# Self-attention, cross-attention and a quantised gated feed-forward over 32 sequences

A Trainium2 kernel in raw Bass, and a series of changes to it. Each change is traced through the code, then its result is given.

The kernel handles 32 sequences as 16 groups of two and runs windowed self-attention, attention over a context and a gated feed-forward block on each group. `run_bodies` gives every engine the same list `STEPS`, in which a lag sets the group a step works on, so one body overlaps steps of several groups. Queries and keys are split into three bf16 parts, which DMAs from the sync engine copy into the first 48 rows of the stacks `s_q`, `s_k`, `c_q` and `c_k`; the tensor engine multiplies these for the scores. Most SBUF buffers have two halves chosen by `g.b`, and the PSUM banks are handed between engines mainly through `filled` and `taken`. Most other ordering comes from counting semaphores such as `s_hi`, `s_lo` and `s_stacked`, which are never reset and are compared with values computed from the group number.

## The inputs

The reference program's inputs, by name, type and shape:

~~~text
x: float32 [32, 128, 128]
ctx_1024: float32 [32, 128, 128]
L0_attn_gamma: float32 [128]
L0_attn_beta: float32 [128]
L0_attn_W_qkv: float32 [384, 128]
L0_attn_W_out: float32 [128, 128]
L0_ffn_w_gate: float32 [512, 128]
L0_ffn_w_up: float32 [512, 128]
L0_ffn_w_down: float32 [128, 512]
~~~

## The kernel

This version passes the check below. Parts that the changes do not touch are left out, as marked.

~~~python
import struct
from contextlib import ExitStack
import concourse.bass as bass
from concourse import mybir
F32 = mybir.dt.float32
BF16 = mybir.dt.bfloat16
ALU = mybir.AluOpType
ACT = mybir.ActivationFunctionType
AX = mybir.AxisListType
B, S, D = 32, 128, 128
H = 16
HD = D // H
FF = 512
FC = FF // 128
WINDOW = 32
EPS = 1e-5
SCALE = float(HD) ** -0.5
MASKED = -1e30
ROUND = 1.5 * 2.0**23
T = 2
NG = B // T
NT = T * S
HPC = 4
CH = H // HPC
CPG = T * CH
PARTS = 3
DATA_ROWS = 6 * HD
MAX_ROW = DATA_ROWS
ROWS = 64
RING = 4
SLOT_Q = [(0, 0), (1, 0), (2, 0), (3, 1), (4, 1), (5, 2)]
SLOT_K = [(0, 0), (1, 1), (2, 2), (3, 0), (4, 1), (5, 0)]
ONE_PAIR = struct.unpack("f", struct.pack("I", 0x3F803F80))[0]
LOADS = len(SLOT_K) + len(SLOT_Q)
FIRST_HALF = {
    0: ([("zT", 0, -1)], [("sP", 0, 1), ("sbase", 0, 0)]),
    1: ([("cmT", 1, 3), ("sadd", 0, 1), ("cmax", 1, 3)], [("qk", 0, -1), ("sOT", 1, 1)]),
    2: ([("snorm", 1, 1), ("v", 0, -1)], [("split", 0, -1), ("xqT", 0, 4)]),
    3: ([("sOn", 1, 1)], [("gu", 0, 4)]),
    4: ([("sP", 1, 1)], [("smT", 0, 0), ("fmul", 0, 4), ("sadd", 1, 1), ("smax", 0, 0), ("xload", 0, -2)]),
    5: ([], [("hq", 0, 4), ("xstats", 0, 1)]),
    6: ([("gu", 1, 4), ("cOT", 0, 3)], [("hT", 0, 4), ("cout", 0, 3)]),
    7: ([("fmul", 1, 4)], [("dn", 0, 4), ("hq", 1, 4)])}
SECOND_HALF = {
    0: ([("y", 0, 4)], [("smT", 1, 0), ("smax", 1, 0), ("hT", 1, 4)]),
    1: ([("xctx", 0, 1)], [("qT", 0, 1), ("dn", 1, 4)]),
    2: ([("cOT", 1, 3)], [("y", 1, 4), ("xsplit", 0, 1), ("cout", 1, 3), ("sstats", 0, -2)]),
    3: ([("fstats", 0, 3)], [("xkeep", 0, 1)]),
    4: ([], [("cmT", 0, 2), ("cmax", 0, 2)]),
# ... lines 50 to 52 left out
def order():
    steps = []
    for half, first, second, v, lags in ((FIRST_HALF, "s1", "c2", "cpv", (0, 3)),
                                         (SECOND_HALF, "c1", "s2", "spv", (2, 0))):
        for i in range(CPG):
            steps.append((first, i, lags[0]))
            steps += half[i][0]
            steps.append((second, i, lags[1]))
            steps += half[i][1]
            if i:
                steps.append((v, i - 1, lags[1]))
        steps.append((v, CPG - 1, lags[1]))
    return steps
STEPS = order()
LAGS = [lag for _, _, lag in STEPS]
FIRST, LAST = min(LAGS), NG - 1 + max(LAGS)
LOOP_FROM = max(LAGS) + 2
LOOP_TO = LOOP_FROM + (NG - 1 + min(LAGS) - LOOP_FROM + 1) // 2 * 2
USES = {"zT": ["a"], "qk": ["a"], "v": ["c"], "smT": ["b"], "cmT": ["b"], "sOT": ["b"], "sOn": ["b"], "sP": ["c"],
        "cOT": ["b"], "qT": ["a"], "xqT": ["a"], "gu": ["a", "c"], "hT": ["a"], "dn": ["c"]}
def fills(step, i):
    if step in ("s1", "c1"):
        return [(f"p1{i % 2}", step)]
    if step in ("s2", "c2"):
        return [(f"p2{i % 2}", step), ("ring", step)]
    if step in ("spv", "cpv"):
        return [("pv", step)] if i % CH == 0 else []
    return [(bank, step) for bank in USES.get(step, [])]
# ... lines 81 to 93 left out
TABLE, PER_BODY = ordinals()
class Group:
    def __init__(self, v, ref):
        self.v, self.ref, self.b = v, ref, ref % 2
    def nth(self, bank, key, i):
        return (self.v - self.ref) * PER_BODY[bank] + TABLE[bank, key, i, self.ref]
def wait(eng, sem, value):
    if not isinstance(value, int) or value > 0:
        eng.wait_ge(sem, value)
def run_bodies(eng, step_of):
    def body(n, ref):
        for step, i, lag in STEPS:
            if 0 <= ref - lag < NG and step in step_of:
                step_of[step](Group(n - lag, ref - lag), i)
    for n in range(FIRST, LOOP_FROM):
        body(n, n)
    with eng.Fori(0, (LOOP_TO - LOOP_FROM) // 2) as pair:
        n = pair * 2 + LOOP_FROM
        body(n, LOOP_FROM)
        body(n + 1, LOOP_FROM + 1)
    for n in range(LOOP_TO, LAST + 1):
        body(n, n)
def build(nc, x, ctx_k, ctx_t, gamma, beta, w_qk, w_v, w_o, w_gate, w_up, w_down, out):
    with ExitStack() as stack:
        def sb(name, shape, dt=F32):
            return stack.enter_context(nc.sbuf_tensor(name, shape, dt))
        def sem(name):
            return stack.enter_context(nc.semaphore(name))
        bank = {n: stack.enter_context(nc.psum_tensor(f"bank_{n}", [128, 512], F32))
# ... lines 123 to 171 left out
        c_qn = sb("c_qn", [128, 2, T, D])
        c_kT = sb("c_kT", [128, 2, NT])
        c_kn = sb("c_kn", [128, 2, T, D])
        c_rest = sb("c_rest", [128, 2, 2, NT])
        c_parts = sb("c_parts", [128, 2, 2, PARTS, NT], BF16)
        c_v = sb("c_v", [128, 2, T, H, 32])
        c_q = sb("c_q", [ROWS, 2, H, NT], BF16)
        c_k = sb("c_k", [ROWS, 2, H, NT], BF16)
        c_neg = sb("c_neg", [128, 2, T, H], BF16)
        c_row = sb("c_row", [H, 2, T, S], BF16)
# ... lines 182 to 187 left out
        f_small = sb("f_small", [128, 2, 12, T])
        f_max = sb("f_max", [128, 2, T])
        f_inv = sb("f_inv", [128, 2, T])
        xc = sb("xc", [128, 2, T, D])
        xr = sb("xr", [128, 2, T, D])
        xq = sb("xq", [128, 2, T, D], BF16)
        xqT = sb("xqT", [128, 2, NT], BF16)
        relu = sb("relu", [128, T, FF])
        relu2 = sb("relu2", [128, T, FF])
        hid = sb("hid", [128, T, FF])
        hr = sb("hr", [128, T, FF])
        hq = sb("hq", [128, T, FF], BF16)
        hT = sb("hT", [128, T, FC, 128], BF16)
        h_small = sb("h_small", [128, T, 5])
        y_out = sb("y_out", [128, 2, T, D])
        consts_in = sem("consts_in")
        pool_set = sem("pool_set")
        stacks_set = sem("stacks_set")
        weights = sem("weights")
        weight_sums = sem("weight_sums")
        x_loaded = sem("x_loaded")
        s_stats = sem("s_stats")
        s_scales = sem("s_scales")
        s_lo = sem("s_lo")
        s_based = sem("s_based")
        s_hi = sem("s_hi")
        s_stacked = sem("s_stacked")
        s_mrow = sem("s_mrow")
        s_norm = sem("s_norm")
        c_loaded = sem("c_loaded")
        c_stats = sem("c_stats")
        c_scales = sem("c_scales")
        c_ctx = sem("c_ctx")
        c_kept = sem("c_kept")
        c_hi = sem("c_hi")
        c_lo = sem("c_lo")
        c_stacked = sem("c_stacked")
        c_mrow = sem("c_mrow")
        c_norm = sem("c_norm")
        f_stats = sem("f_stats")
        f_scales = sem("f_scales")
        f_maxed = sem("f_maxed")
        f_square = sem("f_square")
        f_hidden = sem("f_hidden")
        f_quant = sem("f_quant")
        written = sem("written")
        attn = {"s": (s_q, s_k, s_v, s_neg, s_row, s_oT), "c": (c_q, c_k, c_v, c_neg, c_row, c_oT)}
        stacked = {"s": s_stacked, "c": c_stacked}
        mrow = {"s": s_mrow, "c": c_mrow}
        POOL_SET, WEIGHT_STEPS = 15, 15
        def wait_alone(eng, sem_, value):
            if not isinstance(value, int):
                value = eng.to_reg(value)
                eng.wait_ge(pool_set, 1)
            wait(eng, sem_, value)
        x_v = x.rearrange("(g t) s d -> g s t d", t=T)
        out_v = out.rearrange("(g t) s d -> g s t d", t=T)
        ctx_k_v = ctx_k.rearrange("(g t) s d -> g s t d", t=T)
        ctx_t_v = ctx_t.rearrange("p (g n) -> g p n", n=NT)
        block = stack.enter_context(nc.Block())
        N_SSTATS, N_SSCALES, N_SLO = 2 * T, 8 + 2 * T, 2
        N_CSTATS, N_CSCALES, N_CCTX, N_CLO = 2 * T, 3 + T, 4 + T, 2
        N_FSTATS, N_FSCALES, N_FMAX = 2 * T, 13 + 2 * T, 2
        N_HID, N_NORM = 6, 2 * T
        @block.sync
        def _(sp):
            for dst, src in ((wqk[:], w_qk), (wv[:], w_v), (wo[:], w_o), (wraw[:, 0, :], w_gate),
                             (wraw[:, 1, :], w_up), (wraw[:, 2, :], w_down), (gam[:], gamma), (bet[:], beta)):
                sp.dma_start(dst, src).then_inc(consts_in, 16)
            def load_stacks(g, parts, q_stack, k_stack, sem_):
                for side, st, slots in ((0, q_stack, SLOT_Q), (1, k_stack, SLOT_K)):
                    rows = st[:].rearrange("p b h n -> p b (h n)")
                    for slot, part in slots:
                        sp.dma_start(rows[slot * HD:(slot + 1) * HD, g.b, :], parts[:, g.b, side, part, :])\
                            .then_inc(sem_, 16)
            def xload(g, i):
                wait_alone(sp, s_based, g.v - 1)
                wait_alone(sp, x_loaded, 16 * g.v)
                sp.dma_start(x_in[:, g.b, :, :], x_v[g.v]).then_inc(x_loaded, 16)
            def split(g, i):
                wait_alone(sp, s_lo, N_SLO * (g.v + 1))
                if g.ref >= 2:
                    before = Group(g.v - 2, g.ref - 2)
                    wait_alone(sp, filled["p20"], before.nth("p20", "s2", CPG - 2) + 1)
                    wait_alone(sp, filled["p21"], before.nth("p21", "s2", CPG - 1) + 1)
                load_stacks(g, s_parts, s_q, s_k, s_stacked)
            def ctx_load(g, i):
                if g.ref >= 2:
                    wait_alone(sp, c_ctx, N_CCTX * (g.v - 1))
                sp.dma_start(c_kT[:, g.b, :], ctx_t_v[g.v]).then_inc(c_loaded, 16)
                sp.dma_start(c_kn[:, g.b, :, :], ctx_k_v[g.v]).then_inc(c_loaded, 16)
            def xsplit(g, i):
                wait_alone(sp, c_lo, N_CLO * (g.v + 1))
                wait_alone(sp, c_ctx, N_CCTX * (g.v + 1))
                if g.ref >= 2:
                    before = Group(g.v - 2, g.ref - 2)
                    wait_alone(sp, filled["p20"], before.nth("p20", "c2", CPG - 2) + 1)
                    wait_alone(sp, filled["p21"], before.nth("p21", "c2", CPG - 1) + 1)
                load_stacks(g, c_parts, c_q, c_k, c_stacked)
            def max_rows(a, key):
                q_stack, row = attn[a][0], attn[a][4]
                def step(g, t):
                    wait_alone(sp, taken["b"], g.nth("b", key, t) + 1)
                    sp.dma_start(q_stack[MAX_ROW:MAX_ROW + 1, g.b, :, t * S:(t + 1) * S],
                                 row[:, g.b, t, :]).then_inc(mrow[a], 16)
                return step
            def y_store(g, t):
                if t == T - 1:
                    wait_alone(sp, taken["c"], g.nth("c", "dn", t) + 1)
                    sp.dma_start(out_v[g.v], y_out[:, g.b, :, :]).then_inc(written, 16)
            sp.wait_ge(stacks_set, 2)
            sp.wait_ge(pool_set, POOL_SET)
            run_bodies(sp, {"xload": xload, "split": split, "xstats": ctx_load, "xsplit": xsplit, "y": y_store,
                            "smax": max_rows("s", "smT"),
                            "cmax": max_rows("c", "cmT")})
            sp.wait_ge(written, 16 * NG)
        @block.gpsimd
        def _(pool):
            nc.gpsimd.memset(ident[:], 0.0).then_inc(pool_set, 1)
            nc.gpsimd.memset(ident_b[:], 0.0).then_inc(pool_set, 1)
            nc.gpsimd.memset(mask_qk[:], 0.0).then_inc(pool_set, 1)
            nc.gpsimd.memset(mask_kq[:], 0.0).then_inc(pool_set, 1)
            nc.gpsimd.memset(ones[:], 1.0).then_inc(pool_set, 1)
            nc.gpsimd.memset(minus_half[:], -0.5).then_inc(pool_set, 1)
            nc.gpsimd.memset(minus_round[:], -ROUND).then_inc(pool_set, 1)
            pool.wait_ge(pool_set, 7)
            for m in (ident, ident_b):
                nc.gpsimd.affine_select(out=m[:], in_=m[:], compare_op=ALU.not_equal, fill=1.0, base=0,
# ... lines 316 to 323 left out
            pool.wait_ge(pool_set, 13)
            for st, value in ((c_q, 0.0), (c_k, ONE_PAIR)):
                nc.gpsimd.memset(st[32:ROWS].rearrange("p b h n -> p (b h n)").bitcast(F32), value)\
                    .then_inc(pool_set, 1)
            def scalar(t_, g, k, t):
                return t_[:, g.b, k, t:t + 1]
            def norm_scales(g, small, mv, sem_, n, stats, n_stats):
                wait_alone(pool, stats, n_stats * (g.v + 1))
                wait_alone(pool, sem_, n * g.v)
                var, mean = mv[:, g.b, :, 1], mv[:, g.b, :, 0]
                nc.gpsimd.tensor_scalar(small[:, g.b, 0, :], var, 1.0, EPS, ALU.mult, ALU.add).then_inc(sem_, 1)
                nc.gpsimd.tensor_scalar(small[:, g.b, 2, :], mean, -1.0, 0.0, ALU.mult, ALU.add).then_inc(sem_, 1)
                wait_alone(pool, sem_, n * g.v + 1)
                nc.gpsimd.tensor_tensor(small[:, g.b, 1, :], small[:, g.b, 0, :], minus_half[:], ALU.pow)\
                    .then_inc(sem_, 1)
                wait_alone(pool, sem_, n * g.v + 3)
            def sstats(g, i):
                if g.ref >= 2:
                    before = Group(g.v - 2, g.ref - 2)
                    wait_alone(pool, filled["a"], before.nth("a", "zT", 0) + 1)
                    wait_alone(pool, s_based, g.v - 1)
                n, at = N_SSCALES, g.v * N_SSCALES
# ... lines 346 to 357 left out
                for t in range(T):
                    nc.gpsimd.tensor_scalar(z[:, g.b, t, :], x_in[:, g.b, t, :], scalar(s_small, g, 2, t),
                                            scalar(s_small, g, 7, t), ALU.add, ALU.mult).then_inc(s_scales, 1)
                for t in range(T):
                    nc.gpsimd.tensor_scalar(y[:, g.b, t, :], x_in[:, g.b, t, :], scalar(s_small, g, 2, t),
                                            scalar(s_small, g, 1, t), ALU.add, ALU.mult).then_inc(s_scales, 1)
            def sbase(g, i):
                wait_alone(pool, s_scales, N_SSCALES * (g.v + 1))
                if g.ref >= 2:
                    wait_alone(pool, taken["c"], Group(g.v - 2, g.ref - 2).nth("c", "sP", T - 1) + 1)
                nc.gpsimd.tensor_tensor(base[:, g.b], x_in[:, g.b], y[:, g.b], ALU.add).then_inc(s_based, 1)
            def xctx(g, i):
                if g.ref >= 2:
                    before = Group(g.v - 2, g.ref - 2)
                    wait_alone(pool, ring_used, before.nth("ring", "c2", CPG - 1) + 1)
                    wait_alone(pool, c_stacked, 16 * LOADS * (g.v - 1))
                wait_alone(pool, c_loaded, 32 * (g.v + 1))
                cat = g.v * N_CCTX
                wait_alone(pool, c_ctx, cat)
                kT, rest, parts = c_kT[:, g.b], c_rest[:, g.b, 1], c_parts[:, g.b, 1]
                nc.gpsimd.tensor_scalar(parts[:, 0, :], kT, 1.0, 0.0, ALU.mult, ALU.add).then_inc(c_ctx, 1)
                wait_alone(pool, c_ctx, cat + 1)
                nc.gpsimd.tensor_tensor(rest, kT, parts[:, 0, :], ALU.subtract).then_inc(c_ctx, 1)
                wait_alone(pool, c_ctx, cat + 2)
                nc.gpsimd.tensor_scalar(parts[:, 1, :], rest, 1.0, 0.0, ALU.mult, ALU.add).then_inc(c_ctx, 1)
                wait_alone(pool, c_ctx, cat + 3)
                nc.gpsimd.tensor_tensor(parts[:, 2, :], rest, parts[:, 1, :], ALU.subtract).then_inc(c_ctx, 1)
                for t in range(T):
                    nc.gpsimd.tensor_scalar(c_v[:, g.b, t, :, 0:HD],
                                            c_kn[:, g.b, t, :].rearrange("p (h d) -> p h d", h=H),
                                            1.0, 0.0, ALU.mult, ALU.add).then_inc(c_ctx, 1)
            def xstats(g, i):
                n = N_CSCALES
                if g.ref >= 2:
                    wait_alone(pool, filled["a"], Group(g.v - 2, g.ref - 2).nth("a", "qT", 0) + 1)
                norm_scales(g, c_small, c_mv, c_scales, n, c_stats, N_CSTATS)
                for t in range(T):
# ... lines 395 to 398 left out
            def xkeep(g, i):
                wait_alone(pool, taken["c"], g.nth("c", "sP", T - 1) + 1)
                wait_alone(pool, c_norm, N_NORM * (g.v - 1))
                nc.gpsimd.tensor_scalar(x1c[:, g.b], x1[:, g.b], 1.0, 0.0, ALU.mult, ALU.add).then_inc(c_kept, 1)
            def fstats(g, i):
                n = N_FSCALES
                if g.ref >= 2:
                    before = Group(g.v - 2, g.ref - 2)
                    wait_alone(pool, filled["a"], before.nth("a", "xqT", 0) + 1)
                    wait_alone(pool, f_hidden, T * N_HID * (g.v - 1))
                    wait_alone(pool, taken["c"], before.nth("c", "dn", T - 1) + 1)
                norm_scales(g, f_small, f_mv, f_scales, n, f_stats, N_FSTATS)
                for t in range(T):
                    nc.gpsimd.tensor_scalar(xc[:, g.b, t, :], x2[:, g.b, t, :], scalar(f_small, g, 2, t), 1.0,
                                            ALU.add, ALU.mult).then_inc(f_scales, 1)
            def fmax(g, i):
                at, sm = g.v * N_FSCALES, f_small[:, g.b]
                wait_alone(pool, f_maxed, N_FMAX * g.v + 1)
                nc.gpsimd.tensor_tensor(sm[:, 3, :], sm[:, 1, :], f_max[:, g.b], ALU.mult).then_inc(f_scales, 1)
                wait_alone(pool, f_scales, at + 4 + T)
                nc.gpsimd.tensor_scalar(sm[:, 4, :], sm[:, 3, :], EPS, 3e38, ALU.max, ALU.min).then_inc(f_scales, 1)
# ... lines 420 to 442 left out
                    .then_inc(f_scales, 1)
            pool.wait_ge(weights, 6)
            run_bodies(pool, {"sstats": sstats, "sbase": sbase, "xctx": xctx, "xstats": xstats, "xkeep": xkeep,
                              "fstats": fstats, "fmax": fmax, "finv": finv})
        @block.scalar
        def _(act):
            act.wait_ge(consts_in, 16 * 8)
            def xn_turn(g, i):
                act.wait_ge(filled["a"], g.nth("a", "zT", 0) + 1)
                if g.ref >= 2:
                    act.wait_ge(filled["c"], Group(g.v - 2, g.ref - 2).nth("c", "v", 0) + 1)
                nc.scalar.activation(xnT[:, g.b, :], bank["a"][:, 0:NT], ACT.Identity, bias=bet[:, 0:1],
                                     scale=gam[:, 0:1]).then_inc(taken["a"], 1)
            def qk_high(g, i):
                act.wait_ge(filled["a"], g.nth("a", "qk", 0) + 1)
                wait(act, s_stacked, 16 * LOADS * (g.v - 1))
                nc.scalar.copy(s_parts[:, g.b, :, 0, :], bank["a"][:].rearrange("p (s n) -> p s n", s=2)).then_inc(s_hi, 1)
            def v_take(g, i):
                act.wait_ge(filled["c"], g.nth("c", "v", 0) + 1)
                act.wait_ge(weights, 6)
                if g.ref >= 2:
                    act.wait_ge(ring_used, Group(g.v - 2, g.ref - 2).nth("ring", "s2", CPG - 1) + 1)
                nc.scalar.copy(s_v[:, g.b, :, :, 0:HD].rearrange("p t h d -> p (t h) d"),
                               bank["c"][:, 0:NT].rearrange("p (a d) -> p a d", d=HD)).then_inc(taken["c"], 1)
            def q_high(g, i):
                act.wait_ge(filled["a"], g.nth("a", "qT", 0) + 1)
                wait(act, c_stacked, 16 * LOADS * (g.v - 1))
                nc.scalar.copy(c_parts[:, g.b, 0, 0, :], bank["a"][:, 0:NT]).then_inc(c_hi, 1)
            def exps(key):
                def step(g, i):
                    name = f"p2{i % 2}"
                    act.wait_ge(filled[name], g.nth(name, key, i) + 1)
                    nth = g.nth("ring", key, i)
                    wait(act, ring_used, nth - RING + 1)
                    slot = (CPG * (0 if key == "c2" else 1) + i) % RING
                    nc.scalar.activation(ring[:, slot, :], bank[name][:], ACT.Exp, scale=SCALE)\
                        .then_inc(taken[name], 1)
                return step
            def take_pv(key, step2, oT, okey):
                def step(g, i):
                    if i % CH != CH - 1:
                        return
                    t = i // CH
                    act.wait_ge(ring_used, g.nth("ring", step2, i) + 1)
                    if g.ref >= 1:
                        act.wait_ge(filled["b"], Group(g.v - 1, g.ref - 1).nth("b", okey, t) + 1)
                    nc.scalar.copy(oT[:, t, :], bank["pv"][:]).then_inc(taken["pv"], 1)
                return step
            def on_turn(g, t):
                act.wait_ge(filled["b"], g.nth("b", "sOn", t) + 1)
                nc.scalar.copy(s_onT[:, t, :], bank["b"][:, 0:S]).then_inc(taken["b"], 1)
            def xq_turn(g, i):
                act.wait_ge(filled["a"], g.nth("a", "xqT", 0) + 1)
                if g.ref >= 2:
                    act.wait_ge(filled["c"], Group(g.v - 2, g.ref - 2).nth("c", "gu", T - 1) + 1)
                nc.scalar.copy(xqT[:, g.b, :], bank["a"][:, 0:NT // 2].bitcast(BF16)).then_inc(taken["a"], 1)
            def gate(g, t):
                act.wait_ge(filled["a"], g.nth("a", "gu", t) + 1)
                wait(act, f_square, T * g.v + t - 1)
                nc.scalar.activation(relu[:, t, :], bank["a"][:], ACT.Relu).then_inc(taken["a"], 1)
                act.wait_ge(taken["a"], g.nth("a", "gu", t) + 1)
                wait(act, f_hidden, N_HID * (T * g.v + t - T) + 1)
                nc.scalar.activation(relu2[:, t, :], relu[:, t, :], ACT.Square).then_inc(f_square, 1)
            def h_round(g, t):
                act.wait_ge(pool_set, POOL_SET)
                act.wait_ge(f_hidden, N_HID * (T * g.v + t) + 6)
                if g.ref >= 1:
                    act.wait_ge(filled["a"], Group(g.v - 1, g.ref - 1).nth("a", "hT", t) + 1)
                nc.scalar.activation(hq[:, t, :], hr[:, t, :], ACT.Identity, bias=minus_round[:, 0:1])\
                    .then_inc(f_quant, 1)
            def h_turn(g, t):
                act.wait_ge(filled["a"], g.nth("a", "hT", t) + 1)
                if g.ref >= 1:
                    act.wait_ge(filled["c"], Group(g.v - 1, g.ref - 1).nth("c", "dn", t) + 1)
                nc.scalar.copy(hT[:, t, :, :].rearrange("p c n -> p (c n)"), bank["a"][:, 0:FF // 2].bitcast(BF16))\
                    .then_inc(taken["a"], 1)
# ... lines 519 to 522 left out
        def _(pe):
            mm, tr = nc.tensor.matmul, nc.tensor.transpose
            def free(name, g, key, i):
                wait(pe, taken[name], g.nth(name, key, i))
            def first_scores(a, key):
                q, k = attn[a][0], attn[a][1]
                def step(g, i):
                    name, t, c = f"p1{i % 2}", i // CH, i % CH
                    if i == 0:
                        pe.wait_ge(stacked[a], 16 * LOADS * (g.v + 1))
                    free(name, g, key, i)
                    tok = slice(t * S, (t + 1) * S)
                    if a == "s":
                        mm(bank[name][:].rearrange("p (j k) -> p j k", j=HPC), ident_b[:],
                           mask_qk[:].unsqueeze(1).to_broadcast([128, HPC, S]), start=True, stop=False,
                           skip_group_check=True)
                    for j in range(HPC):
                        last = mm(bank[name][:, j * S:(j + 1) * S], q[0:DATA_ROWS, g.b, c * HPC + j, tok],
                                  k[0:DATA_ROWS, g.b, c * HPC + j, tok], start=(a == "c"), stop=True,
                                  skip_group_check=True)
                    last.then_inc(filled[name], 1)
# ... lines 544 to 546 left out
                def step(g, t):
                    free("b", g, key, t)
                    for p in range(2):
                        name = f"p1{p}"
                        pe.wait_ge(taken[name], g.nth(name, a + "1", t * CH + CH - 2 + p) + 1)
                    tr(bank["b"][0:H, 0:S // 2].bitcast(BF16), neg[:, g.b, t, :], ident_b[:])\
                        .then_inc(filled["b"], 1)
# ... lines 554 to 556 left out
                def step(g, i):
                    name, t, c = f"p2{i % 2}", i // CH, i % CH
                    if c == 0:
                        pe.wait_ge(mrow[a], 16 * (T * g.v + t + 1))
                    free(name, g, key, i)
                    tok = slice(t * S, (t + 1) * S)
                    if a == "s":
                        mm(bank[name][:].rearrange("p (j k) -> p j k", j=HPC), ident_b[:],
                           mask_kq[:].unsqueeze(1).to_broadcast([128, HPC, S]), start=True, stop=False,
                           skip_group_check=True)
                    for j in range(HPC):
                        last = mm(bank[name][:, j * S:(j + 1) * S], k[0:ROWS, g.b, c * HPC + j, tok],
                                  q[0:ROWS, g.b, c * HPC + j, tok], start=(a == "c"), stop=True,
                                  skip_group_check=True)
                    last.then_inc(filled[name], 1)
                return step
            def products(a, key):
                v = attn[a][2]
                key2 = a + "2"
                def step(g, i):
                    t, c = i // CH, i % CH
                    name = f"p2{i % 2}"
                    pe.wait_ge(taken[name], g.nth(name, key2, i) + 1)
                    if c == 0:
                        free("pv", g, key, i)
                        if a == "s":
                            pe.wait_ge(taken["c"], g.nth("c", "v", 0) + 1)
                        else:
                            pe.wait_ge(c_ctx, N_CCTX * (g.v + 1))
                    slot = (CPG * (0 if a == "c" else 1) + i) % RING
                    for j in range(HPC):
                        last = mm(bank["pv"][32 * j:32 * j + 32, c * S:(c + 1) * S],
                                  v[:, g.b, t, c * HPC + j, :], ring[:, slot, j * S:(j + 1) * S],
                                  start=True, stop=True, skip_group_check=True)
                    last.then_inc(ring_used, 1)
                return step
            def turn_o(g, t, key, step, oT):
                free("b", g, key, t)
                pe.wait_ge(taken["pv"], g.nth("pv", step, t * CH) + 1)
                for c in range(CH):
                    last = tr(bank["b"][:, c * 128:(c + 1) * 128], oT[:, t, c * S:(c + 1) * S], ident[:])
                last.then_inc(filled["b"], 1)
            def z_turn(g, i):
                free("a", g, "zT", 0)
                pe.wait_ge(s_scales, N_SSCALES * g.v + 8 + T)
                for t in range(T):
                    last = tr(bank["a"][:, t * S:(t + 1) * S], z[:, g.b, t, :], ident[:])
                last.then_inc(filled["a"], 1)
            def qk_project(g, i):
                free("a", g, "qk", 0)
                pe.wait_ge(taken["a"], g.nth("a", "zT", 0) + 1)
                mm(bank["a"][:, 0:NT], wqk[:, 0, :], xnT[:, g.b, :], start=True, stop=True, skip_group_check=True)
                mm(bank["a"][:, NT:2 * NT], wqk[:, 1, :], xnT[:, g.b, :], start=True, stop=True,
                   skip_group_check=True).then_inc(filled["a"], 1)
            def v_project(g, i):
                free("c", g, "v", 0)
                pe.wait_ge(taken["a"], g.nth("a", "zT", 0) + 1)
                for t in range(T):
                    last = mm(bank["c"][:, t * S:(t + 1) * S], xnT[:, g.b, t * S:(t + 1) * S], wv[:],
                              start=True, stop=True, skip_group_check=True)
                last.then_inc(filled["c"], 1)
            def on_turn(g, t):
                free("b", g, "sOn", t)
                pe.wait_ge(taken["b"], g.nth("b", "sOT", t) + 1)
                tr(bank["b"][:, 0:S], s_o[:, t, :], ident[:]).then_inc(filled["b"], 1)
            def out_project(g, t):
                free("c", g, "sP", t)
                pe.wait_ge(taken["b"], g.nth("b", "sOn", t) + 1)
                mm(bank["c"][:, 0:D], s_onT[:, t, :], wo[:], start=True, stop=True,
                   skip_group_check=True).then_inc(filled["c"], 1)
            def q_turn(g, i):
                free("a", g, "qT", 0)
                pe.wait_ge(c_scales, N_CSCALES * g.v + 3 + T)
                for t in range(T):
                    last = tr(bank["a"][:, t * S:(t + 1) * S], c_qn[:, g.b, t, :], ident[:])
                last.then_inc(filled["a"], 1)
            def xq_turn(g, i):
                free("a", g, "xqT", 0)
                pe.wait_ge(f_scales, N_FSCALES * g.v + 8 + 2 * T)
                view = bank["a"][:, 0:NT // 2].bitcast(BF16)
                for t in range(T):
                    last = tr(view[:, t * S:(t + 1) * S], xq[:, g.b, t, :], ident_b[:])
                last.then_inc(filled["a"], 1)
            def gate_up(g, t):
                tok = slice(t * S, (t + 1) * S)
                free("a", g, "gu", t)
                pe.wait_ge(taken["a"], g.nth("a", "xqT", 0) + 1)
                mm(bank["a"][:], xqT[:, g.b, tok], wq[:, 0, :], start=True, stop=True).then_inc(filled["a"], 1)
                free("c", g, "gu", t)
                mm(bank["c"][:], xqT[:, g.b, tok], wq[:, 1, :], start=True, stop=True).then_inc(filled["c"], 1)
            def h_turn(g, t):
                free("a", g, "hT", t)
                pe.wait_ge(f_quant, T * g.v + t + 1)
                view = bank["a"][:, 0:FF // 2].bitcast(BF16)
                for c in range(FC):
                    last = tr(view[:, c * 128:(c + 1) * 128], hq[:, t, c * 128:(c + 1) * 128], ident_b[:])
                last.then_inc(filled["a"], 1)
            def down(g, t):
                free("c", g, "dn", t)
                pe.wait_ge(taken["a"], g.nth("a", "hT", t) + 1)
                for c in range(FC):
                    last = mm(bank["c"][:, 0:D], hT[:, t, c, :], wq[:, 2, c * D:(c + 1) * D],
                              start=(c == 0), stop=(c == FC - 1))
                last.then_inc(filled["c"], 1)
# ... lines 661 to 664 left out
            run_bodies(pe, {"s1": first_scores("s", "s1"), "c1": first_scores("c", "c1"),
# ... lines 666 to 669 left out
                            "sOT": lambda g, t: turn_o(g, t, "sOT", "spv", s_oT), "sOn": on_turn, "sP": out_project,
                            "cOT": lambda g, t: turn_o(g, t, "cOT", "cpv", c_oT), "qT": q_turn,
                            "xqT": xq_turn, "gu": gate_up, "hT": h_turn, "dn": down})
        @block.vector
        def _(dve):
            V = nc.vector
            for st, value in ((s_q, 0.0), (s_k, ONE_PAIR)):
                V.memset(st[32:ROWS].rearrange("p b h n -> p (b h n)").bitcast(F32), value).then_inc(stacks_set, 1)
            dve.wait_ge(consts_in, 16 * 8)
            V.tensor_reduce(wsum[:], wraw[:], AX.X, ALU.add, apply_absolute_value=True).then_inc(weights, 1)
# ... lines 680 to 682 left out
            for v in (s_v, c_v):
                V.memset(v[:].rearrange("p b t h c -> p (b t h) c")[:, :, HD:HD + 1], 1.0).then_inc(weights, 1)
            dve.wait_ge(weight_sums, 1)
            V.tensor_scalar(wmean[:], bank["pv"][:, 0:3], 1.0 / (D * FF), EPS, ALU.mult, ALU.max)\
# ... lines 687 to 698 left out
            dve.wait_ge(weights, 14)
            V.tensor_scalar(wq[:], wraw[:], 1.0, None, ALU.min).then_inc(weights, 1)
            def stats(src, bn, mv, sem_, n, g):
                for t in range(T):
                    V.bn_stats(bn[:, g.b, t, :], src[:, g.b, t, :]).then_inc(sem_, 1)
                wait_alone(dve, sem_, n * g.v + T)
                for t in range(T):
                    V.bn_aggr(mv[:, g.b, t, :], bn[:, g.b, t, :]).then_inc(sem_, 1)
            def sstats(g, i):
                dve.wait_ge(x_loaded, 16 * (g.v + 1))
                wait(dve, s_scales, N_SSCALES * (g.v - 1))
                stats(x_in, s_bn, s_mv, s_stats, N_SSTATS, g)
            def split(g, i):
                dve.wait_ge(s_hi, g.v + 1)
                wait(dve, s_lo, N_SLO * g.v)
                wait(dve, s_stacked, 16 * LOADS * (g.v - 1))
                rest, parts = s_rest[:, g.b], s_parts[:, g.b]
                V.tensor_tensor(rest, bank["a"][:].rearrange("p (s n) -> p s n", s=2), parts[:, :, 0, :], ALU.subtract).then_inc(taken["a"], 1)
                dve.wait_ge(taken["a"], g.nth("a", "qk", 0) + 1)
                V.tensor_copy(parts[:, :, 1, :], rest).then_inc(s_lo, 1)
                dve.wait_ge(s_lo, N_SLO * g.v + 1)
                V.tensor_tensor(parts[:, :, 2, :], rest, parts[:, :, 1, :], ALU.subtract).then_inc(s_lo, 1)
            def maxima(a, key):
                neg = attn[a][3]
                def step(g, i):
                    name, t, c = f"p1{i % 2}", i // CH, i % CH
                    dve.wait_ge(filled[name], g.nth(name, key, i) + 1)
                    if g.ref >= 2 and c == 0:
                        dve.wait_ge(filled["b"], Group(g.v - 2, g.ref - 2).nth("b", a + "mT", t) + 1)
                    V.tensor_reduce(neg[:, g.b, t, c * HPC:(c + 1) * HPC],
                                    bank[name][:].rearrange("p (j k) -> p j k", j=HPC), AX.X, ALU.max,
                                    negate=True).then_inc(taken[name], 1)
                return step
            def max_take(a, key):
                row = attn[a][4]
                def step(g, t):
                    dve.wait_ge(filled["b"], g.nth("b", key, t) + 1)
                    wait(dve, mrow[a], 16 * (T * g.v + t - 2 * T + 1))
                    V.tensor_copy(row[:, g.b, t, :], bank["b"][0:H, 0:S // 2].bitcast(BF16))\
                        .then_inc(taken["b"], 1)
                return step
            def normalise(g, t, key, rs, o, sem_, per):
                heads = bank["b"][:].rearrange("p (h c) -> p h c", c=32)
                dve.wait_ge(filled["b"], g.nth("b", key, t) + 1)
                wait(dve, sem_, per * (T * g.v + t))
                V.reciprocal(rs[:, t, :], heads[:, :, HD]).then_inc(sem_, 1)
                dve.wait_ge(sem_, per * (T * g.v + t) + 1)
                return V.tensor_tensor(o[:, t, :].rearrange("p (h d) -> p h d", h=H), heads[:, :, 0:HD],
                                       rs[:, t, :].unsqueeze(2).to_broadcast([128, H, HD]), ALU.mult)
            def snorm(g, t):
                if g.ref >= 1:
                    dve.wait_ge(filled["b"], Group(g.v - 1, g.ref - 1).nth("b", "sOn", t) + 1)
                normalise(g, t, "sOT", s_rs, s_o, s_norm, 1).then_inc(taken["b"], 1)
            def sadd(g, t):
                dve.wait_ge(filled["c"], g.nth("c", "sP", t) + 1)
                dve.wait_ge(s_based, g.v + 1)
                if g.ref >= 2:
                    dve.wait_ge(c_scales, N_CSCALES * (g.v - 1))
                    dve.wait_ge(c_kept, g.v - 1)
                V.tensor_tensor(x1[:, g.b, t, :], bank["c"][:, 0:D], base[:, g.b, t, :], ALU.add)\
                    .then_inc(taken["c"], 1)
            def xstats(g, i):
                dve.wait_ge(taken["c"], g.nth("c", "sP", T - 1) + 1)
                wait(dve, c_scales, N_CSCALES * (g.v - 1))
                stats(x1, c_bn, c_mv, c_stats, N_CSTATS, g)
            def xsplit(g, i):
                dve.wait_ge(c_hi, g.v + 1)
                wait(dve, c_lo, N_CLO * g.v)
                rest, parts = c_rest[:, g.b, 0], c_parts[:, g.b, 0]
                V.tensor_tensor(rest, bank["a"][:, 0:NT], parts[:, 0, :], ALU.subtract).then_inc(taken["a"], 1)
                dve.wait_ge(taken["a"], g.nth("a", "qT", 0) + 1)
                V.tensor_copy(parts[:, 1, :], rest).then_inc(c_lo, 1)
                dve.wait_ge(c_lo, N_CLO * g.v + 1)
                V.tensor_tensor(parts[:, 2, :], rest, parts[:, 1, :], ALU.subtract).then_inc(c_lo, 1)
            def cout(g, t):
                at = 2 * (T * g.v + t)
                normalise(g, t, "cOT", c_rs, c_o, c_norm, 2).then_inc(taken["b"], 1)
                dve.wait_ge(taken["b"], g.nth("b", "cOT", t) + 1)
                if g.ref >= 2:
                    dve.wait_ge(taken["c"], Group(g.v - 2, g.ref - 2).nth("c", "dn", t) + 1)
                    dve.wait_ge(f_scales, N_FSCALES * (g.v - 1))
                dve.wait_ge(c_kept, g.v + 1)
                V.tensor_tensor(x2[:, g.b, t, :], c_o[:, t, :], x1c[:, g.b, t, :], ALU.add).then_inc(c_norm, 1)
            def fstats(g, i):
                dve.wait_ge(c_norm, N_NORM * (g.v + 1))
                wait(dve, f_scales, N_FSCALES * (g.v - 1))
                stats(x2, f_bn, f_mv, f_stats, N_FSTATS, g)
            def fmax(g, i):
                dve.wait_ge(f_scales, N_FSCALES * g.v + 3 + T)
                V.tensor_reduce(f_max[:, g.b, :], xc[:, g.b], AX.X, ALU.max, apply_absolute_value=True)\
                    .then_inc(f_maxed, 1)
            def finv(g, i):
                dve.wait_ge(f_scales, N_FSCALES * g.v + 5 + T)
                V.reciprocal(f_inv[:, g.b, :], f_small[:, g.b, 4, :]).then_inc(f_maxed, 1)
            def fmul(g, t):
                at = N_HID * (T * g.v + t)
                dve.wait_ge(f_square, T * g.v + t + 1)
                dve.wait_ge(filled["c"], g.nth("c", "gu", t) + 1)
                wait(dve, f_hidden, at)
                wait(dve, f_quant, T * (g.v - 1) + t + 1)
                sm = h_small[:, t, :]
                V.tensor_tensor(hid[:, t, :], relu2[:, t, :], bank["c"][:], ALU.mult).then_inc(taken["c"], 1)
# ... lines 801 to 816 left out
            def y_sum(g, t):
                dve.wait_ge(filled["c"], g.nth("c", "dn", t) + 1)
                wait(dve, written, 16 * (g.v - 1))
                V.scalar_tensor_tensor(out=y_out[:, g.b, t, :], in0=bank["c"][:, 0:D], scalar=h_small[:, t, 4:5],
                                       in1=x2[:, g.b, t, :], op0=ALU.mult, op1=ALU.add).then_inc(taken["c"], 1)
# ... lines 822 to 825 left out
def kernel(x, ctx_1024, L0_attn_gamma, L0_attn_beta, L0_attn_W_qkv, L0_attn_W_out, L0_ffn_w_gate, L0_ffn_w_up,
# ... lines 827 to 832 left out
    def by_dim(w):
        return w.reshape(H, HD, D).transpose(2, 1, 0).reshape(D, D)
# ... lines 835 to 849 left out
    args = [nc.dram_tensor(f"in_{n}", a.shape, mybir.dt.from_np(a.dtype), kind="ExternalInput").ap()
            for n, a in arrays.items()]
    out = nc.dram_tensor("out", (B, S, D), F32, kind="ExternalOutput").ap()
# ... lines 853 to 856 left out
~~~

## The check

Each version is built for the chip and then run in the instruction-level simulator with its race detector on. The run must end, and the outputs must be finite and agree with the reference within bounds. A version can fail by a data race (a PSUM bank conflict among them), a semaphore race, a deadlock, NaN or inf, wrong values, a read of memory that it has not written, or a refusal by the build. The simulator fills memory that was never written with NaN and refuses most reads of bytes that still belong to an earlier tile.

## Change 1, to the kernel above

~~~diff
--- before.py
+++ after.py
@@ -28,8 +28,8 @@
 MAX_ROW = DATA_ROWS
 ROWS = 64
 RING = 4
+SLOT_K = [(0, 3), (3, 2), (5, 1)]
 SLOT_Q = [(0, 0), (1, 0), (2, 0), (3, 1), (4, 1), (5, 2)]
-SLOT_K = [(0, 0), (1, 1), (2, 2), (3, 0), (4, 1), (5, 0)]
 ONE_PAIR = struct.unpack("f", struct.pack("I", 0x3F803F80))[0]
 LOADS = len(SLOT_K) + len(SLOT_Q)
 FIRST_HALF = {
@@ -200,6 +200,8 @@
         hT = sb("hT", [128, T, FC, 128], BF16)
         h_small = sb("h_small", [128, T, 5])
         y_out = sb("y_out", [128, 2, T, D])
+        s_spill = nc.dram_tensor("s_spill", (2, 2, PARTS, 128, NT), BF16, kind="Internal").ap()
+        c_spill = nc.dram_tensor("c_spill", (2, 2, PARTS, 128, NT), BF16, kind="Internal").ap()
         consts_in = sem("consts_in")
         pool_set = sem("pool_set")
         stacks_set = sem("stacks_set")
@@ -211,6 +213,7 @@
         s_lo = sem("s_lo")
         s_based = sem("s_based")
         s_hi = sem("s_hi")
+        s_spilled = sem("s_spilled")
         s_stacked = sem("s_stacked")
         s_mrow = sem("s_mrow")
         s_norm = sem("s_norm")
@@ -221,6 +224,7 @@
         c_kept = sem("c_kept")
         c_hi = sem("c_hi")
         c_lo = sem("c_lo")
+        c_spilled = sem("c_spilled")
         c_stacked = sem("c_stacked")
         c_mrow = sem("c_mrow")
         c_norm = sem("c_norm")
@@ -254,23 +258,31 @@
             for dst, src in ((wqk[:], w_qk), (wv[:], w_v), (wo[:], w_o), (wraw[:, 0, :], w_gate),
                              (wraw[:, 1, :], w_up), (wraw[:, 2, :], w_down), (gam[:], gamma), (bet[:], beta)):
                 sp.dma_start(dst, src).then_inc(consts_in, 16)
-            def load_stacks(g, parts, q_stack, k_stack, sem_):
-                for side, st, slots in ((0, q_stack, SLOT_Q), (1, k_stack, SLOT_K)):
-                    rows = st[:].rearrange("p b h n -> p b (h n)")
-                    for slot, part in slots:
-                        sp.dma_start(rows[slot * HD:(slot + 1) * HD, g.b, :], parts[:, g.b, side, part, :])\
-                            .then_inc(sem_, 16)
+            def load_stacks(g, spill, q_stack, k_stack, sem_):
+                q_rows = q_stack[:].rearrange("p b h n -> p b (h n)")
+                k_rows = k_stack[:].rearrange("p b h n -> p b (h n)")
+                parts = spill.rearrange("b s c (d h) n -> b s (c d) (h n)", h=H)
+                for slot, part in SLOT_Q:
+                    sp.dma_start(q_rows[slot * HD:(slot + 1) * HD, g.b, :],
+                                 parts[g.b, 0, part * HD:(part + 1) * HD, :]).then_inc(sem_, 16)
+                for slot, n in SLOT_K:
+                    sp.dma_start(k_rows[slot * HD:(slot + n) * HD, g.b, :],
+                                 parts[g.b, 1, 0:n * HD, :]).then_inc(sem_, 16)
             def xload(g, i):
                 wait_alone(sp, s_based, g.v - 1)
                 wait_alone(sp, x_loaded, 16 * g.v)
                 sp.dma_start(x_in[:, g.b, :, :], x_v[g.v]).then_inc(x_loaded, 16)
             def split(g, i):
                 wait_alone(sp, s_lo, N_SLO * (g.v + 1))
+                wait_alone(sp, s_stacked, 16 * LOADS * (g.v - 1))
+                sp.dma_start(s_spill[g.b].rearrange("s c p n -> p (s c) n"),
+                             s_parts[:, g.b].rearrange("p s c n -> p (s c) n")).then_inc(s_spilled, 16)
+                wait_alone(sp, s_spilled, 16 * (g.v + 1))
                 if g.ref >= 2:
                     before = Group(g.v - 2, g.ref - 2)
                     wait_alone(sp, filled["p20"], before.nth("p20", "s2", CPG - 2) + 1)
                     wait_alone(sp, filled["p21"], before.nth("p21", "s2", CPG - 1) + 1)
-                load_stacks(g, s_parts, s_q, s_k, s_stacked)
+                load_stacks(g, s_spill, s_q, s_k, s_stacked)
             def ctx_load(g, i):
                 if g.ref >= 2:
                     wait_alone(sp, c_ctx, N_CCTX * (g.v - 1))
@@ -279,11 +291,15 @@
             def xsplit(g, i):
                 wait_alone(sp, c_lo, N_CLO * (g.v + 1))
                 wait_alone(sp, c_ctx, N_CCTX * (g.v + 1))
+                wait_alone(sp, c_stacked, 16 * LOADS * (g.v - 1))
+                sp.dma_start(c_spill[g.b].rearrange("s c p n -> p (s c) n"),
+                             c_parts[:, g.b].rearrange("p s c n -> p (s c) n")).then_inc(c_spilled, 16)
+                wait_alone(sp, c_spilled, 16 * (g.v + 1))
                 if g.ref >= 2:
                     before = Group(g.v - 2, g.ref - 2)
                     wait_alone(sp, filled["p20"], before.nth("p20", "c2", CPG - 2) + 1)
                     wait_alone(sp, filled["p21"], before.nth("p21", "c2", CPG - 1) + 1)
-                load_stacks(g, c_parts, c_q, c_k, c_stacked)
+                load_stacks(g, c_spill, c_q, c_k, c_stacked)
             def max_rows(a, key):
                 q_stack, row = attn[a][0], attn[a][4]
                 def step(g, t):
@@ -370,7 +386,7 @@
                 if g.ref >= 2:
                     before = Group(g.v - 2, g.ref - 2)
                     wait_alone(pool, ring_used, before.nth("ring", "c2", CPG - 1) + 1)
-                    wait_alone(pool, c_stacked, 16 * LOADS * (g.v - 1))
+                    wait_alone(pool, c_spilled, 16 * (g.v - 1))
                 wait_alone(pool, c_loaded, 32 * (g.v + 1))
                 cat = g.v * N_CCTX
                 wait_alone(pool, c_ctx, cat)
@@ -466,7 +482,7 @@
                                bank["c"][:, 0:NT].rearrange("p (a d) -> p a d", d=HD)).then_inc(taken["c"], 1)
             def q_high(g, i):
                 act.wait_ge(filled["a"], g.nth("a", "qT", 0) + 1)
-                wait(act, c_stacked, 16 * LOADS * (g.v - 1))
+                wait(act, c_spilled, 16 * (g.v - 1))
                 nc.scalar.copy(c_parts[:, g.b, 0, 0, :], bank["a"][:, 0:NT]).then_inc(c_hi, 1)
             def exps(key):
                 def step(g, i):
@@ -711,7 +727,7 @@
             def split(g, i):
                 dve.wait_ge(s_hi, g.v + 1)
                 wait(dve, s_lo, N_SLO * g.v)
-                wait(dve, s_stacked, 16 * LOADS * (g.v - 1))
+                wait(dve, s_spilled, 16 * (g.v - 1))
                 rest, parts = s_rest[:, g.b], s_parts[:, g.b]
                 V.tensor_tensor(rest, bank["a"][:].rearrange("p (s n) -> p s n", s=2), parts[:, :, 0, :], ALU.subtract).then_inc(taken["a"], 1)
                 dve.wait_ge(taken["a"], g.nth("a", "qk", 0) + 1)
~~~

The change writes `s_parts` and `c_parts` to DRAM and fills the stacks from `s_spill` and `c_spill`, with the K loads merged through a new `SLOT_K`. Two things are to be checked: whether every engine that rewrites a half of `s_parts` or `c_parts` is ordered after the spill that reads it, and whether the merged loads put each part in the rows it had.

`s_parts` has two writers. The vector engine's `split` waits for `s_spilled` at `16 * (g.v - 1)`. The sync engine waits for `16 * (g.v + 1)` right after each spill, so spills never overlap and that count means the spill of group `g.v - 2` has ended. `qk_high` waits for `s_stacked` at `16 * LOADS * (g.v - 1)`. Groups up to `g.v - 3` supply `16 * LOADS * (g.v - 2)` of it; the rest comes from loads issued after that spill's wait. In `c_parts`, `q_high` and `xctx` wait for `c_spilled`, and the vector engine's `xsplit` follows `q_high` through `c_hi`. Every writer comes after the spill.

The view `"b s c (d h) n -> b s (c d) (h n)"` gives part c the rows from 8c, each in the order of partitions 16d + h that the direct loads had. `(0, 3)`, `(3, 2)` and `(5, 1)` place parts 0, 1, 2, then 0, 1, then 0 in slots 0 to 5, the order of the six old pairs. `LOADS` becomes 9 and every printed wait on `s_stacked` or `c_stacked` is computed from it. Each load is issued after its spill has landed. In the tensor engine's stream `first_scores` of group `g.v - 1` waits for all loads through that group before the "qk" or "qT" of group `g.v`, on which the next spill depends, so no spill overwrites DRAM that a load still reads.

Verdict: it passes the check.

Result: the version passed the check.

## Change 2, on top of change 1

~~~diff
--- before.py
+++ after.py
@@ -471,7 +471,7 @@
                                      scale=gam[:, 0:1]).then_inc(taken["a"], 1)
             def qk_high(g, i):
                 act.wait_ge(filled["a"], g.nth("a", "qk", 0) + 1)
-                wait(act, s_stacked, 16 * LOADS * (g.v - 1))
+                wait(act, s_spilled, 16 * (g.v - 1))
                 nc.scalar.copy(s_parts[:, g.b, :, 0, :], bank["a"][:].rearrange("p (s n) -> p s n", s=2)).then_inc(s_hi, 1)
             def v_take(g, i):
                 act.wait_ge(filled["c"], g.nth("c", "v", 0) + 1)
@@ -482,7 +482,7 @@
                                bank["c"][:, 0:NT].rearrange("p (a d) -> p a d", d=HD)).then_inc(taken["c"], 1)
             def q_high(g, i):
                 act.wait_ge(filled["a"], g.nth("a", "qT", 0) + 1)
-                wait(act, c_spilled, 16 * (g.v - 1))
+                wait(act, c_stacked, 16 * LOADS * (g.v - 1))
                 nc.scalar.copy(c_parts[:, g.b, 0, 0, :], bank["a"][:, 0:NT]).then_inc(c_hi, 1)
             def exps(key):
                 def step(g, i):
@@ -727,7 +727,7 @@
             def split(g, i):
                 dve.wait_ge(s_hi, g.v + 1)
                 wait(dve, s_lo, N_SLO * g.v)
-                wait(dve, s_spilled, 16 * (g.v - 1))
+                wait(dve, s_stacked, 16 * LOADS * (g.v - 1))
                 rest, parts = s_rest[:, g.b], s_parts[:, g.b]
                 V.tensor_tensor(rest, bank["a"][:].rearrange("p (s n) -> p s n", s=2), parts[:, :, 0, :], ALU.subtract).then_inc(taken["a"], 1)
                 dve.wait_ge(taken["a"], g.nth("a", "qk", 0) + 1)
~~~

The change makes `qk_high` wait on `s_spilled`, and returns `q_high` to `c_stacked` and the vector engine's `split` to `s_stacked`. Two things are to be checked: whether `s_spilled` at `16 * (g.v - 1)` shows that the last spill from that half of `s_parts` has ended, and whether the `c_stacked` wait orders `q_high` after the spill that reads `c_parts`.

Each `split` on the sync engine issues one spill, worth 16 counts, and then runs `wait_alone(sp, s_spilled, 16 * (g.v + 1))`. The next spill cannot start before those counts arrive. So `16 * (g.v - 1)` is reached exactly when spills 0 to `g.v - 2` have ended; for group 5 that is 64, the spills of groups 0 to 3, and group 3 used the same half. The spill itself waited for `s_lo`, so the vector engine's reads of part 0 are over too. `qk_high` overwrites a free half.

With `LOADS` at 9, a group's context loads add 144 to `c_stacked`. `q_high` waits for 144 times `g.v - 1`, while groups up to `g.v - 3` supply only 144 times `g.v - 2`. The remainder comes from loads issued after `c_spilled` reached `16 * (g.v - 1)`, so the spill that reads this half has ended. The same sum places the vector engine's `split` after its spill. All these loads belong to earlier groups, and `first_scores` of group `g.v - 1` waits for them before the tensor engine reaches the "qk" or "qT" that the waiting steps follow, so no circle arises.

Verdict: it passes the check.

Result: the version passed the check.

## Change 3, to the kernel above

~~~diff
--- before.py
+++ after.py
@@ -232,6 +232,7 @@
         f_quant = sem("f_quant")
         written = sem("written")
         attn = {"s": (s_q, s_k, s_v, s_neg, s_row, s_oT), "c": (c_q, c_k, c_v, c_neg, c_row, c_oT)}
+        parts_of = {"s": s_parts, "c": c_parts}
         stacked = {"s": s_stacked, "c": c_stacked}
         mrow = {"s": s_mrow, "c": c_mrow}
         POOL_SET, WEIGHT_STEPS = 15, 15
@@ -254,36 +255,49 @@
             for dst, src in ((wqk[:], w_qk), (wv[:], w_v), (wo[:], w_o), (wraw[:, 0, :], w_gate),
                              (wraw[:, 1, :], w_up), (wraw[:, 2, :], w_down), (gam[:], gamma), (bet[:], beta)):
                 sp.dma_start(dst, src).then_inc(consts_in, 16)
-            def load_stacks(g, parts, q_stack, k_stack, sem_):
-                for side, st, slots in ((0, q_stack, SLOT_Q), (1, k_stack, SLOT_K)):
-                    rows = st[:].rearrange("p b h n -> p b (h n)")
-                    for slot, part in slots:
-                        sp.dma_start(rows[slot * HD:(slot + 1) * HD, g.b, :], parts[:, g.b, side, part, :])\
-                            .then_inc(sem_, 16)
+            def load_stack(g, a, side, of_parts):
+                rows = attn[a][side][:].rearrange("p b h n -> p b (h n)")
+                for slot, part in (SLOT_Q, SLOT_K)[side]:
+                    if part in of_parts:
+                        sp.dma_start(rows[slot * HD:(slot + 1) * HD, g.b, :], parts_of[a][:, g.b, side, part, :])\
+                            .then_inc(stacked[a], 16)
+            def stacks_free(g, a):
+                if g.ref >= 2:
+                    before = Group(g.v - 2, g.ref - 2)
+                    wait_alone(sp, filled["p20"], before.nth("p20", a + "2", CPG - 2) + 1)
+                    wait_alone(sp, filled["p21"], before.nth("p21", a + "2", CPG - 1) + 1)
             def xload(g, i):
                 wait_alone(sp, s_based, g.v - 1)
                 wait_alone(sp, x_loaded, 16 * g.v)
                 sp.dma_start(x_in[:, g.b, :, :], x_v[g.v]).then_inc(x_loaded, 16)
+            def high_parts(g, i):
+                stacks_free(g, "s")
+                wait_alone(sp, s_hi, g.v + 1)
+                load_stack(g, "s", 0, (0,))
+                load_stack(g, "s", 1, (0,))
             def split(g, i):
+                wait_alone(sp, s_lo, N_SLO * g.v + 1)
+                load_stack(g, "s", 0, (1,))
+                load_stack(g, "s", 1, (1,))
                 wait_alone(sp, s_lo, N_SLO * (g.v + 1))
-                if g.ref >= 2:
-                    before = Group(g.v - 2, g.ref - 2)
-                    wait_alone(sp, filled["p20"], before.nth("p20", "s2", CPG - 2) + 1)
-                    wait_alone(sp, filled["p21"], before.nth("p21", "s2", CPG - 1) + 1)
-                load_stacks(g, s_parts, s_q, s_k, s_stacked)
+                load_stack(g, "s", 0, (2,))
+                load_stack(g, "s", 1, (2,))
             def ctx_load(g, i):
                 if g.ref >= 2:
                     wait_alone(sp, c_ctx, N_CCTX * (g.v - 1))
                 sp.dma_start(c_kT[:, g.b, :], ctx_t_v[g.v]).then_inc(c_loaded, 16)
                 sp.dma_start(c_kn[:, g.b, :, :], ctx_k_v[g.v]).then_inc(c_loaded, 16)
+            def q_parts(g, i):
+                stacks_free(g, "c")
+                wait_alone(sp, c_hi, g.v + 1)
+                load_stack(g, "c", 0, (0,))
+                wait_alone(sp, c_ctx, N_CCTX * (g.v + 1))
+                load_stack(g, "c", 1, range(PARTS))
             def xsplit(g, i):
+                wait_alone(sp, c_lo, N_CLO * g.v + 1)
+                load_stack(g, "c", 0, (1,))
                 wait_alone(sp, c_lo, N_CLO * (g.v + 1))
-                wait_alone(sp, c_ctx, N_CCTX * (g.v + 1))
-                if g.ref >= 2:
-                    before = Group(g.v - 2, g.ref - 2)
-                    wait_alone(sp, filled["p20"], before.nth("p20", "c2", CPG - 2) + 1)
-                    wait_alone(sp, filled["p21"], before.nth("p21", "c2", CPG - 1) + 1)
-                load_stacks(g, c_parts, c_q, c_k, c_stacked)
+                load_stack(g, "c", 0, (2,))
             def max_rows(a, key):
                 q_stack, row = attn[a][0], attn[a][4]
                 def step(g, t):
@@ -297,7 +311,8 @@
                     sp.dma_start(out_v[g.v], y_out[:, g.b, :, :]).then_inc(written, 16)
             sp.wait_ge(stacks_set, 2)
             sp.wait_ge(pool_set, POOL_SET)
-            run_bodies(sp, {"xload": xload, "split": split, "xstats": ctx_load, "xsplit": xsplit, "y": y_store,
+            run_bodies(sp, {"xload": xload, "qk": high_parts, "split": split, "xstats": ctx_load, "qT": q_parts,
+                            "xsplit": xsplit, "y": y_store,
                             "smax": max_rows("s", "smT"),
                             "cmax": max_rows("c", "cmT")})
             sp.wait_ge(written, 16 * NG)
~~~

The change splits the stack loads by part, issuing each group's first ones earlier, in the new steps `high_parts` and `q_parts`. Two things are to be checked: whether each load waits for a count of `s_hi`, `s_lo`, `c_hi`, `c_lo` or `c_ctx` that covers the part it reads, and whether full counts of `s_stacked` and `c_stacked` still mean that group's loads have all landed.

`qk_high` writes part 0 of both sides and raises `s_hi` by 1; `high_parts` waits for `g.v + 1`. The vector engine's `split` raises `s_lo` once after part 1 and once after part 2, so `N_SLO * g.v + 1` covers part 1 and `N_SLO * (g.v + 1)` covers part 2. For the context, `c_hi` covers query part 0, `c_lo` counts query parts 1 and 2 in the same two steps, and the six counts of `c_ctx` per group cover all key parts. `stacks_free` stands before each group's first load. Every load follows the write it reads.

Self-attention issues 3 + 3 loads for part 0, 2 + 2 for part 1 and 1 + 1 for part 2. The context issues 3 + 6, then 2, then 1. Both make 12, or 192 counts, equal to `16 * LOADS`. The next group's loads cannot fill a gap: in the tensor engine's stream the `first_scores` wait of "s1" precedes the next group's "qk", on which its `s_hi` depends, and "c1" precedes "qT" likewise. A full count means that the group has landed. The `stacks_free` waits name "s2" of the previous body and "c2" of the first half of the same body, and "xctx" stands before "qT", so moving these waits earlier closes no circle.

Verdict: it passes the check.

Result: the version passed the check.

## Change 4, on top of change 1

~~~diff
--- before.py
+++ after.py
@@ -471,7 +471,7 @@
                                      scale=gam[:, 0:1]).then_inc(taken["a"], 1)
             def qk_high(g, i):
                 act.wait_ge(filled["a"], g.nth("a", "qk", 0) + 1)
-                wait(act, s_stacked, 16 * LOADS * (g.v - 1))
+                wait(act, s_spilled, 16 * (g.v - 1))
                 nc.scalar.copy(s_parts[:, g.b, :, 0, :], bank["a"][:].rearrange("p (s n) -> p s n", s=2)).then_inc(s_hi, 1)
             def v_take(g, i):
                 act.wait_ge(filled["c"], g.nth("c", "v", 0) + 1)
~~~

The change makes `qk_high` wait for `s_spilled` at `16 * (g.v - 1)` in place of `s_stacked` at `16 * LOADS * (g.v - 1)`. Two things are to be checked: whether that count shows that the spill two groups earlier has finished reading this half of `s_parts`, and whether reuse of `s_spill` stays ordered after its stack loads without the wait in `qk_high`.

In the version it starts from, the sync engine's `split` issues one spill per group, adds 16 to `s_spilled`, and waits for `16 * (g.v + 1)` before going on. Two spills are never in flight together, so a count of `16 * (g.v - 1)` belongs to groups 0 to `g.v - 2` alone. Group `g.v - 2` is the last that used this half, and the spill is the only DMA that reads `s_parts`. It was issued after `s_lo` had both counts of its group, so the vector engine's reads had ended as well. `qk_high` may write.

`s_spill` is rewritten by the sync engine, which itself runs `wait_alone(sp, s_stacked, 16 * LOADS * (g.v - 1))` before the spill. The loads of group `g.v - 1` cannot stand in for missing ones: the tensor engine's "s1" of that group waits for all counts through `g.v - 1`, 144 times `g.v`, before its stream reaches "qk" of group `g.v`. `qk_high`, `s_hi`, `s_lo` and the new spill all follow that projection, so the old loads have landed.

Verdict: it passes the check.

Result: the version passed the check.

## Change 5, on top of change 3

~~~diff
--- before.py
+++ after.py
@@ -294,6 +294,8 @@
                 wait_alone(sp, c_ctx, N_CCTX * (g.v + 1))
                 load_stack(g, "c", 1, range(PARTS))
             def xsplit(g, i):
+                wait_alone(sp, c_hi, g.v + 1)
+                load_stack(g, "c", 0, (0,))
                 wait_alone(sp, c_lo, N_CLO * g.v + 1)
                 load_stack(g, "c", 0, (1,))
                 wait_alone(sp, c_lo, N_CLO * (g.v + 1))
~~~

The change makes the sync engine's `xsplit` wait on `c_hi` and load part 0 of the queries into `c_q`, which `q_parts` also loads. Two things are to be checked: whether the `c_q` rows written by both loads are free of unordered accesses, and whether `c_stacked` rises by `16 * LOADS` per group, as the waits in `first_scores`, `q_high` and `xctx` assume.

`q_parts` runs `load_stack(g, "c", 0, (0,))`, three loads into slots 0, 1 and 2 of `c_q`, rows 0 to 23. Later in the same body `xsplit` issues the same three loads into the same half. Between them the sync engine waits on `c_ctx` and `c_hi`, and from group 3 on also on `taken["c"]` in `y_store`, none of which shows that a load has landed; no wait names `c_stacked`, which reports the first loads as landed. The Trainium skill's page "DMA: Bandwidth & Descriptors" says that on one queue a later write may finish before an earlier one. From group 0 on, two writes of rows 0 to 23 are therefore unordered, a data race in `c_q`.

A group now issues 9 + 3 + 2 + 1 = 15 loads, 240 counts against `16 * LOADS` = 192. The first twelve, 144 + 48, already satisfy `first_scores` without rows 24 to 47. The repeated write is met first, being issued one body before "c1" of that group. It carries equal bytes, so either order of the two writes leaves the same rows; the short count could expose unfilled rows.

Verdict: it fails with a data race.

Result: the version failed with a data race.

~~~text
RaceCondition: Single-core race (core 0)
WRITE(c_q) without proper synchronization with prior op WRITE(c_q) that updates c_stacked to 16, but this WRITE only waited on c_stacked >= 0. Both are SDMA packets (numbered per (queue, engine) ring, over the whole run, in the order their producers registered them): prior is packets on HWDGE queue of SP (qSPDynamicHW) engines 0,1,2,3,4,5,6,7 (#54 on engine 0); current is packets on HWDGE queue of SP (qSPDynamicHW) engines 0,1,2,3,4,5,6,7 (#63 on engine 0): same ring (engine 0), but no packet from #54 up to (not including) #63 carries DMB or WB, and a bit on the later packet itself orders noth [cut]
[cut]
~~~
